# GNN layer with residual norm: spacer instructions, last edge batch on the tensor engine, and buffer reuse in the node phase

A Trainium2 kernel in raw Bass, reviewed for correctness before it was run.

## The reference

~~~python
import numpy as np
import jax
import jax.numpy as jnp
def _softmax(x, axis=-1):
    return jax.nn.softmax(x, axis=axis)
def _gelu(x):
    return jax.nn.gelu(x, approximate=True)
def _silu(x):
    return jax.nn.silu(x)
def _sigmoid(x):
    return jax.nn.sigmoid(x)
def _layernorm(x, axis=-1, eps=1e-05):
    m = jnp.mean(x, axis=axis, keepdims=True)
    v = jnp.var(x, axis=axis, keepdims=True)
    return (x - m) / jnp.sqrt(v + eps)
def _scatter_add(tgt, idx, src, axis=0):
    return tgt.at[idx].add(src)
def _segment_sum(src, seg, n):
    return jax.ops.segment_sum(src, seg, n)
kernel_name = 'mk_gnn_resnorm_d1_gnn_r64_a62aba'
def setup_inputs(seed: int=0):
    np.random.seed(seed)
    _w = jnp.asarray
    def _rec_inputs():
        import jax
        import jax.numpy as jnp
        _gk = jax.random.key(seed)
        x = -0.0003713 + 1 * jax.random.normal(jax.random.fold_in(_gk, 1), (100000, 128), jnp.float32)
        src = jax.random.randint(jax.random.fold_in(_gk, 2), (50000,), 0, 100000, jnp.int32)
        dst = jnp.minimum((100000 * jax.random.uniform(jax.random.fold_in(_gk, 3), (50000,)) ** 2.0).astype(jnp.int32), 99999)
        _o = jnp.argsort(dst, stable=True)
        src = src[_o]
        dst = dst[_o]
        edge_attr_64 = 0.000155561 + 1.00019 * jax.random.normal(jax.random.fold_in(_gk, 11), (50000, 64), jnp.float32)
        return (x, src, dst, edge_attr_64)
    x, src, dst, edge_attr_64 = _rec_inputs()
    def _L0_gnn_setup():
        import jax, jax.numpy as jnp
        import numpy as np
        N, E, D, ED = (100000, 9375, 128, 64)
        RMS_EPS = 1.1920929e-07
        DEG_POWER = 0.5
        key = jax.random.key(seed)
        ks = jax.random.split(key, 12)
        s = 0.05
        return {'x': jax.random.normal(ks[0], (N, D), jnp.float32), 'edge_index': jax.random.randint(ks[1], (2, E), 0, N, jnp.int32), 'edge_attr': jax.random.normal(ks[2], (E, ED), jnp.float32), 'W1n': jax.random.normal(ks[3], (D, D), jnp.float32) * s, 'b1n': jnp.zeros((D,), jnp.float32), 'W2n': jax.random.normal(ks[4], (D, D), jnp.float32) * s, 'b2n': jnp.zeros((D,), jnp.float32), 'W1e': jax.random.normal(ks[5], (ED, D), jnp.float32) * s, 'b1e': jnp.zeros((D,), jnp.float32), 'W2e': jax.random.normal(ks[6], (D, D), jnp.float32) * s, 'b2e': jnp.zeros((D,), jnp.float32), 'gin_eps': jnp.float32(0.0), 'rms_w': jnp.ones((D,), jnp.float32)}
    _L0_gnn_all = _L0_gnn_setup()
    _L0_gnn_in = {k: v for k, v in _L0_gnn_all.items() if k in ('W1n', 'b1n', 'W2n', 'b2n', 'W1e', 'b1e', 'W2e', 'b2e', 'gin_eps', 'rms_w')}
    del _L0_gnn_all
    return {'x': x, 'src': src, 'dst': dst, 'edge_attr_64': edge_attr_64, 'L0_gnn_W1n': _L0_gnn_in['W1n'], 'L0_gnn_b1n': _L0_gnn_in['b1n'], 'L0_gnn_W2n': _L0_gnn_in['W2n'], 'L0_gnn_b2n': _L0_gnn_in['b2n'], 'L0_gnn_W1e': _L0_gnn_in['W1e'], 'L0_gnn_b1e': _L0_gnn_in['b1e'], 'L0_gnn_W2e': _L0_gnn_in['W2e'], 'L0_gnn_b2e': _L0_gnn_in['b2e'], 'L0_gnn_gin_eps': _L0_gnn_in['gin_eps'], 'L0_gnn_rms_w': _L0_gnn_in['rms_w']}
def reference(x, src, dst, edge_attr_64, L0_gnn_W1n, L0_gnn_b1n, L0_gnn_W2n, L0_gnn_b2n, L0_gnn_W1e, L0_gnn_b1e, L0_gnn_W2e, L0_gnn_b2e, L0_gnn_gin_eps, L0_gnn_rms_w):
    import jax
    import jax.numpy as jnp
    def _L0_gnn_ref(x, edge_index, edge_attr, W1n, b1n, W2n, b2n, W1e, b1e, W2e, b2e, gin_eps, rms_w):
        import jax, jax.numpy as jnp
        import numpy as np
        N, E, D, ED = (100000, 9375, 128, 64)
        RMS_EPS = 1.1920929e-07
        DEG_POWER = 0.5
        src, dst = (edge_index[0], edge_index[1])
        n = x.shape[0]
        deg = jnp.maximum(jnp.zeros((n,), x.dtype).at[dst].add(1.0), 1.0)
        edge_weight = (deg[src] * deg[dst]) ** (-DEG_POWER)
        edge_msg = jax.nn.relu(edge_attr @ W1e + b1e) @ W2e + b2e
        messages = (x[src] + edge_msg) * edge_weight[:, None]
        agg = jax.ops.segment_sum(messages, dst, num_segments=n)
        combined = (1.0 + gin_eps) * x + agg
        h = jax.nn.relu(combined @ W1n + b1n) @ W2n + b2n
        out = h + x
        out = out * jax.lax.rsqrt(jnp.mean(out * out, axis=-1, keepdims=True) + RMS_EPS) * rms_w
        return out
    edge_index = jnp.stack([src, dst])
    x = _layernorm(x + _L0_gnn_ref(x, edge_index, edge_attr_64, L0_gnn_W1n, L0_gnn_b1n, L0_gnn_W2n, L0_gnn_b2n, L0_gnn_W1e, L0_gnn_b1e, L0_gnn_W2e, L0_gnn_b2e, L0_gnn_gin_eps, L0_gnn_rms_w), axis=-1)
    return x
_drawn_inputs = setup_inputs
def setup_inputs(seed=0):
    import zlib
    import numpy as np
    out = dict(_drawn_inputs(seed))
    spreads = {'L0_gnn_b1n': (0.0, 0.413),
     'L0_gnn_b2n': (0.0, 0.1),
     'L0_gnn_b1e': (0.0, 2.0),
     'L0_gnn_b2e': (0.0, 2.0),
     'L0_gnn_rms_w': (1.0, 0.2)}
    factors = {'edge_attr_64': 6.833, 'L0_gnn_W1e': 6.826, 'L0_gnn_W2e': 5.415}
    for name, (base, spread) in spreads.items():
        noise = np.random.default_rng([zlib.crc32(name.encode()), seed]).standard_normal(out[name].shape)
        drawn = base * np.exp(spread * noise) if base else spread * noise
        out[name] = jnp.asarray(drawn.astype(out[name].dtype))
    for name, factor in factors.items():
        out[name] = (out[name] * factor).astype(out[name].dtype)
    return out
~~~

## The kernel before

This version failed with a semaphore race:

~~~text
SemaphoreRace: PE (I-2737) waits for semaphore $128 ea_in1 >= 784, which can be met by SP (I-136) (incremented it to 784) and also by SP (I-137) (incremented it to 800): on hardware the wait may pass after either.
~~~

~~~python
import concourse.bass as bass
from concourse import mybir
from contextlib import ExitStack
class Count:
    def __init__(self, i, per, base):
        self.i, self.per, self.base = i, per, base
    def __add__(self, k):
        return Count(self.i, self.per, self.base + k)
    def __sub__(self, k):
        return Count(self.i, self.per, self.base - k)
    def __mul__(self, k):
        return Count(self.i, self.per * k, self.base * k)
    def __floordiv__(self, k):
        assert self.per % k == 0
        return Count(self.i, self.per // k, self.base // k)
    def value(self):
        return self.i * self.per + self.base if self.base >= 0 else self.i * self.per - -self.base
def build(nc, x, src, dst, edge_attr, W1n, b1n, W2n, b2n, W1e, b1e, W2e, b2e, gin_eps, rms_w, out):
    f32 = mybir.dt.float32
    bf16 = mybir.dt.bfloat16
    f16 = mybir.dt.float16
    i32 = mybir.dt.int32
    ALU = mybir.AluOpType
    ACT = mybir.ActivationFunctionType
    P = 128
    N, D = x.shape
    E, ED = edge_attr.shape
    RMS_EPS = 1.1920929e-07
    LN_EPS = 1e-05
    TB = 4
    W = TB * P
    TILES = -(-E // P)
    BATCHES = -(-TILES // TB)
    BATCHES += BATCHES % 2
    FULL = E // P
    REST = E - FULL * P
    CH = TB
    assert BATCHES * TB <= CH * P and FULL // P == CH - 1
    NO_NODE = 2 * N
    SKIP = 1000000.0
    HIGH = -(-N // P)
    HIGH += HIGH % 2
    HCH = -(-HIGH // P)
    NPP = N // P
    NREM = N - NPP * P
    BN = 8
    BLOCKS = -(-(NPP + 1) // BN)
    LASTC = NPP - (BLOCKS - 1) * BN
    assert 0 < LASTC < BN
    STEPS = 2 * BLOCKS
    XR = 4
    agg_d = nc.dram_tensor("agg_scratch", (N, D), f32)
    tab_d = nc.dram_tensor("rsqrt_degree_scratch", (HCH * P * P, 1), f32)
    seg_d = nc.dram_tensor("segment_number_scratch", (CH * P * P,), bf16)
    agg_rows = agg_d[:, :]
    tab_rows = tab_d[:, :]
    with ExitStack() as ctx:
        def sb(name, shape, dt=f32):
            return ctx.enter_context(nc.sbuf_tensor(name, shape, dt))
        def sem(name):
            return ctx.enter_context(nc.semaphore(name))
        def sems(name, n):
            return [sem(f"{name}{i}") for i in range(n)]
        ident = sb("ident", [P, P])
        iota_i = sb("iota_i", [P, HIGH], i32)
        iota_h = sb("iota_h", [P, HIGH], f16)
        gidx_i = sb("gidx_i", [P, CH, P], i32)
        gidx = sb("gidx", [P, CH, P])
        ones = sb("ones", [P, P])
        ones_b = sb("ones_b", [P, P], bf16)
        zeros = sb("zeros", [P, 4096])
        w1e = sb("w1e", [ED, D])
        w2e = sb("w2e", [D, D])
        w1n = sb("w1n", [D, D])
        w2n = sb("w2n", [D, D])
        b1e_c = sb("b1e_c", [D, 1])
        b1n_c = sb("b1n_c", [D, 1])
        rms_b = sb("rms_b", [P, D])
        eps1 = sb("eps1", [P, 1])
        bias_f = sb("bias_f", [P, 2, D])
        bias_r = sb("bias_r", [P, 2, D])
        bias_s = sb("bias_s", [P, 2, D])
        bias_p = sb("bias_p", [P, 2, D], bf16)
        bias = sb("bias", [P, 2, TB, D], bf16)
        src_r = sb("src_r", [P, CH, P], i32)
        dst_r = sb("dst_r", [P, CH, P], i32)
        nxt_r = sb("nxt_r", [P, CH, P], i32)
        prv_r = sb("prv_r", [P, CH, P], i32)
        hi_r = sb("hi_r", [P, CH, P], i32)
        lo_r = sb("lo_r", [P, CH, P], i32)
        SRC, SCAT, SEG, RDEG, HI, LO = range(6)
        rows = [sb(f"rows{k}", [P, CH, P]) for k in range(6)]
        cols = [sb(f"cols{k}", [P, CH * P]) for k in range(6)]
        dst_f = sb("dst_f", [P, CH, P])
        nxt_f = sb("nxt_f", [P, CH, P])
        prv_f = sb("prv_f", [P, CH, P])
        new_f = sb("new_f", [P, CH, P])
        fst_f = sb("fst_f", [P, CH, P])
        seg_b = sb("seg_b", [P, CH, P], bf16)
        open_row = sb("open_row", [1, CH * P + 1])
        open_in = sb("open_in", [1, CH * P])
        open_col = sb("open_col", [P, CH])
        oh_hi = sb("oh_hi", [P, 2, TB, HIGH], f16)
        oh_lo = sb("oh_lo", [P, 2, TB, P], f16)
        cnt = sb("cnt", [P, HCH * P])
        tab = sb("tab", [P, HCH * P])
        gat_i = sb("gat_i", [P, 2, TB], i32)
        sca_i = sb("sca_i", [P, 2, TB], i32)
        rdg = sb("rdg", [P, 2, TB])
        ea = sb("ea", [P, 2, TB, ED])
        segq = sb("segq", [P, 2, W], bf16)
        xs = sb("xs", [P, 2, TB, D])
        ds = sb("ds", [P, 2, TB])
        eaT = sb("eaT", [ED, 2, W])
        he = sb("he", [P, 2, W])
        msg = sb("msg", [P, 2, TB, D])
        same = sb("same", [P, 2, TB, P])
        carry = sb("carry", [P, 2, TB, P])
        sums = sb("sums", [P, 2, D])
        scaled = sb("scaled", [P, 2, TB, D])
        xn = sb("xn", [P, XR, BN, D])
        ag = sb("ag", [P, XR, BN, D])
        on = sb("on", [P, 2, BN, D])
        comb = sb("comb", [P, 2, TB, D])
        cT = sb("cT", [P, 2, W])
        hn = sb("hn", [P, 2, W])
        res = sb("res", [P, 2, TB, D])
        rw = sb("rw", [P, 2, TB, D])
        yn = sb("yn", [P, 2, TB, D])
        junk = sb("junk", [P, D])
        ssq = sb("ssq", [P, 2, TB])
        rin = sb("rin", [P, 2, TB])
        rrt = sb("rrt", [P, 2, TB])
        st6 = sb("st6", [P, 2, TB, 6])
        mv = sb("mv", [P, 2, TB, 2])
        vin = sb("vin", [P, 2, TB])
        vrt = sb("vrt", [P, 2, TB])
        ps = [ctx.enter_context(nc.psum_tensor(f"bank{i}", [P, 512], f32)) for i in range(8)]
        zero_set = sem("zero_set")
        consts = sem("consts")
        ident_s = sem("ident_s")
        pads_set = sem("pads_set")
        rows_in = sem("rows_in")
        wts_in = sem("wts_in")
        agg_zeroed = sem("agg_zeroed")
        dchain = sem("dchain")
        achain = sem("achain")
        pchain = sem("pchain")
        lasts_ready = sem("lasts_ready")
        lasts_turned = sem("lasts_turned")
        open_scanned = sem("open_scanned")
        open_turned = sem("open_turned")
        len_ready = sem("len_ready")
        rdeg_ready = sem("rdeg_ready")
        rows_ready = sem("rows_ready")
        cols_turned = sem("cols_turned")
        cols_ready = sem("cols_ready")
        seg_out = sem("seg_out")
        onehot = sem("onehot")
        counted = sem("counted")
        cnt_ready = sem("cnt_ready")
        cnt_turned = sem("cnt_turned")
        tab_inv = sem("tab_inv")
        tab_ready = sem("tab_ready")
        tab_out = sem("tab_out")
        ea_in = sems("ea_in", 2)
        segq_in = sems("segq_in", 2)
        xs_in = sems("xs_in", 2)
        ds_in = sems("ds_in", 2)
        scattered = sems("scattered", 2)
        gidx_ready = sem("gidx_ready")
        sidx_ready = sem("sidx_ready")
        eaT_done = sem("eaT_done")
        eaT_ready = sem("eaT_ready")
        h_done = sem("h_done")
        h_ready = sem("h_ready")
        m_done = sem("m_done")
        msg_ready = sem("msg_ready")
        masks_ready = sem("masks_ready")
        tile_summed = sem("tile_summed")
        sums_ready = sem("sums_ready")
        scaled_ready = sem("scaled_ready")
        xn_in = sems("xn_in", XR)
        ag_in = sems("ag_in", XR)
        out_sent = sems("out_sent", 2)
        xe_ready = sem("xe_ready")
        comb_ready = sem("comb_ready")
        cT_done = sem("cT_done")
        cT_ready = sem("cT_ready")
        hn_done = sem("hn_done")
        hn_ready = sem("hn_ready")
        o_done = sem("o_done")
        res_ready = sem("res_ready")
        rw_ready = sem("rw_ready")
        ssq_ready = sem("ssq_ready")
        rin_ready = sem("rin_ready")
        rrt_ready = sem("rrt_ready")
        y_ready = sem("y_ready")
        vin_ready = sem("vin_ready")
        vrt_ready = sem("vrt_ready")
        fin_ready = sem("fin_ready")
        dve_a = sem("dve_a")
        dve_b = sem("dve_b")
        dve_c = sem("dve_c")
        dve_d = sem("dve_d")
        block = ctx.enter_context(nc.Block())
        def at(n):
            return n.value() if isinstance(n, Count) else n
        def need(eng, s, value):
            if not (isinstance(value, int) and value <= 0):
                eng.wait_ge(s, at(value))
        def apart(eng, spare):
            eng.reg_add(spare, spare, 1)
        def run(eng, total, unroll, step, tail=0, head=1, peel=0):
            rounds = total // unroll - peel
            for n in range(head * unroll):
                step(n, n % unroll)
            with eng.Fori(head, rounds) as i:
                for u in range(unroll):
                    step(Count(i, unroll, u), u)
            for n in range(rounds * unroll, total + tail):
                step(n, n % unroll)
        def live(n, total):
            return not isinstance(n, int) or 0 <= n < total
        def block_loads(B):
            return (B // XR + 1 + (isinstance(B, int) and B == BLOCKS - 1)) * 16
        ZERO_COLS = 32
        ZERO_DMAS = -(-NPP // ZERO_COLS) + 1
        ROW_DMAS = 13
        def index_rows(eng, tile, a, off):
            lo = 1 if off < 0 else 0
            n = 0
            if off < 0:
                eng.dma_start(tile[0:1, 0, 1:P], a[0:P - 1].rearrange("(o c) -> o c", o=1)).then_inc(rows_in, 16)
                eng.dma_start(tile[1:P, 0, :], a[P + off:P * P + off].rearrange("(p c) -> p c", c=P)).then_inc(rows_in, 16)
                n += 2
            span = P * P * (CH - 1)
            eng.dma_start(tile[:, lo:CH - 1, :],
                          a[lo * P * P + off:span + off].rearrange("(k p c) -> p k c", p=P, c=P)).then_inc(rows_in, 16)
            more = FULL - P * (CH - 1)
            eng.dma_start(tile[0:more, CH - 1, :],
                          a[span + off:FULL * P + off].rearrange("(p c) -> p c", c=P)).then_inc(rows_in, 16)
            eng.dma_start(tile[more:more + 1, CH - 1, 0:REST - off],
                          a[FULL * P + off:E].rearrange("(o c) -> o c", o=1)).then_inc(rows_in, 16)
            return n + 3
        x_main = x[0:NPP * P, :].rearrange("(p i) d -> p i d", p=P)
        ag_main = agg_d[0:NPP * P, :].rearrange("(p i) d -> p i d", p=P)
        out_main = out[0:NPP * P, :].rearrange("(p i) d -> p i d", p=P)
        @block.sync
        def _(sp):
            spare = sp.alloc_register("sp_spare")
            sp.reg_mov(spare, 0)
            sp.wait_ge(pads_set, 4)
            sent = 0
            for tile, a, off in ((dst_r, dst, 0), (nxt_r, dst, 1), (prv_r, dst, -1), (src_r, src, 0)):
                sent += index_rows(sp, tile, a, off)
            assert 16 * sent == 16 * (ROW_DMAS + 1)
            for o, i in ((w1e[:, :], W1e), (w2e[:, :], W2e), (w1n[:, :], W1n), (w2n[:, :], W2n),
                         (b1e_c[:, :], b1e.rearrange("(p o) -> p o", o=1)),
                         (b1n_c[:, :], b1n.rearrange("(p o) -> p o", o=1)),
                         (rms_b[:, :], rms_w.rearrange("(o d) -> o d", o=1).partition_broadcast(P)),
                         (eps1[:, :], gin_eps.rearrange("(o d) -> o d", o=1).partition_broadcast(P)),
                         (bias_f[:, 0, :], b2e.rearrange("(o d) -> o d", o=1).partition_broadcast(P)),
                         (bias_f[:, 1, :], b2n.rearrange("(o d) -> o d", o=1).partition_broadcast(P))):
                sp.dma_start(o, i).then_inc(wts_in, 16)
            sp.wait_ge(rows_ready, 1)
            sp.dma_start(seg_d[:].rearrange("(k p c) -> p k c", p=P, c=P), seg_b[:, :, :]).then_inc(seg_out, 16)
            sp.wait_ge(seg_out, 16)
            def edge_loads(b, u):
                s = u % 2
                need(sp, eaT_done, b - 1)
                apart(sp, spare)
                if isinstance(b, int) and b * W + W > E:
                    whole = FULL - b * TB
                    sp.dma_start(ea[:, s, 0:whole, :],
                                 edge_attr[b * W:FULL * P, :].rearrange("(j p) d -> p j d", p=P)).then_inc(ea_in[s], 16)
                    sp.dma_start(ea[0:REST, s, whole, :], edge_attr[FULL * P:E, :]).then_inc(ea_in[s], 16)
                else:
                    sp.dma_start(ea[:, s, :, :],
                                 edge_attr[bass.ds(at(b * W), W), :].rearrange("(j p) d -> p j d", p=P)).then_inc(ea_in[s], 16)
                need(sp, masks_ready, b - 1)
                apart(sp, spare)
                sp.dma_start(segq[:, s, :],
                             seg_d[bass.ds(at(b * W), W)].rearrange("(o c) -> o c", o=1).partition_broadcast(P)
                             ).then_inc(segq_in[s], 16)
            run(sp, BATCHES, 2, edge_loads, peel=1)
            for s in range(2):
                sp.wait_ge(scattered[s], 16 * TB * (BATCHES // 2))
            def node_block(B, u):
                s = u % XR
                if live(B - 5, BLOCKS):
                    o = (u - 5) % 2
                    need(sp, fin_ready, (B - 5) * 2 + 2)
                    if isinstance(B, int) and B - 5 == BLOCKS - 1:
                        sp.dma_start(out_main[:, (B - 5) * BN:NPP, :], on[:, o, 0:LASTC, :]).then_inc(out_sent[o], 16)
                        sp.dma_start(out[NPP * P:N, :], on[0:NREM, o, LASTC, :]).then_inc(out_sent[o], 16)
                    else:
                        sp.dma_start(out_main[:, bass.ds(at((B - 5) * BN), BN), :], on[:, o, :, :]).then_inc(out_sent[o], 16)
                if live(B, BLOCKS):
                    need(sp, y_ready, B * 2 - (2 * XR - 2))
                    need(sp, comb_ready, B * 2 - (2 * XR - 2))
                    for t, d, view, s_in in ((xn, x, x_main, xn_in), (ag, agg_d, ag_main, ag_in)):
                        if isinstance(B, int) and B == BLOCKS - 1:
                            sp.dma_start(t[:, s, 0:LASTC, :], view[:, B * BN:NPP, :]).then_inc(s_in[s], 16)
                            sp.dma_start(t[0:NREM, s, LASTC, :], d[NPP * P:N, :]).then_inc(s_in[s], 16)
                        else:
                            sp.dma_start(t[:, s, :, :], view[:, bass.ds(at(B * BN), BN), :]).then_inc(s_in[s], 16)
            run(sp, BLOCKS, XR, node_block, tail=5, head=2)
            for o in range(2):
                blocks = len(range(o, BLOCKS, 2))
                sp.wait_ge(out_sent[o], 16 * (blocks + int((BLOCKS - 1) % 2 == o)))
        @block.gpsimd
        def _(pool):
            spare = pool.alloc_register("pool_spare")
            pool.reg_mov(spare, 0)
            pool.memset(zeros[:, :], 0.0).then_inc(zero_set, 1)
            for t, v in ((dst_r, NO_NODE), (nxt_r, NO_NODE), (prv_r, NO_NODE), (src_r, 0)):
                pool.memset(t[:, :, :], v).then_inc(pads_set, 1)
            pool.memset(ident[:, :], 0.0).then_inc(pchain, 1)
            pool.wait_ge(pchain, 1)
            pool.affine_select(out=ident[:, :], in_=ident[:, :], compare_op=ALU.not_equal, fill=1.0, base=0,
                               pattern=[[-1, P]], channel_multiplier=1).then_inc(ident_s, 1)
            pool.iota(iota_i[:, :], pattern=[[1, HIGH]], base=0, channel_multiplier=0).then_inc(consts, 1)
            pool.iota(gidx_i[:, :, :], pattern=[[P * P, CH], [1, P]], base=0, channel_multiplier=P).then_inc(consts, 1)
            pool.memset(ones[:, :], 1.0).then_inc(consts, 1)
            pool.memset(ones_b[:, :], 1.0).then_inc(consts, 1)
            pool.memset(cnt[:, :], 0.0).then_inc(consts, 1)
            pool.memset(ea[:, :, :, :], 0.0).then_inc(consts, 1)
            def gathers(b, u):
                s = u % 2
                if live(b, BATCHES):
                    pool.wait_ge(gidx_ready, at(b + 1))
                    need(pool, msg_ready, b - 1)
                    apart(pool, spare)
                    for j in range(TB):
                        pool.indirect_dma_start(out=xs[:, s, j, :], out_offset=None, in_=x,
                                                in_offset=bass.IndirectOffsetOnAxis(ap=gat_i[:, s, j:j + 1], axis=0)
                                                ).then_inc(xs_in[s], 16)
                    if isinstance(b, int) and b == 0:
                        pool.wait_ge(tab_out, 16)
                    need(pool, masks_ready, b - 1)
                    apart(pool, spare)
                    for j in range(TB):
                        pool.indirect_dma_start(out=ds[:, s, j:j + 1], out_offset=None, in_=tab_rows,
                                                in_offset=bass.IndirectOffsetOnAxis(ap=gat_i[:, s, j:j + 1], axis=0)
                                                ).then_inc(ds_in[s], 16)
                c = b - 2
                if live(c, BATCHES):
                    if isinstance(c, int) and c == 0:
                        pool.wait_ge(agg_zeroed, ZERO_DMAS * 16)
                    pool.wait_ge(sidx_ready, at(c + 1))
                    for j in range(TB):
                        pool.wait_ge(scaled_ready, at(c * TB + j + 1))
                        apart(pool, spare)
                        pool.indirect_dma_start(out=agg_rows,
                                                out_offset=bass.IndirectOffsetOnAxis(ap=sca_i[:, s, j:j + 1], axis=0),
                                                in_=scaled[:, s, j, :], in_offset=None,
                                                bounds_check=N - 1, oob_is_err=False).then_inc(scattered[s], 16)
            run(pool, BATCHES, 2, gathers, tail=2)
            def node_step(n, u):
                if live(n, STEPS):
                    s, xsl, h = u % 2, (u // 2) % XR, (u % 2) * TB
                    B = (n) // 2
                    loads = block_loads(B)
                    pool.wait_ge(xn_in[xsl], at(loads))
                    pool.wait_ge(ag_in[xsl], at(loads))
                    need(pool, cT_done, n - 1)
                    apart(pool, spare)
                    pool.tensor_scalar(comb[:, s, :, :], xn[:, xsl, h:h + TB, :], eps1[:, 0:1], None,
                                       ALU.mult).then_inc(xe_ready, 1)
                    pool.wait_ge(xe_ready, at(n + 1))
                    pool.tensor_tensor(comb[:, s, :, :], comb[:, s, :, :], ag[:, xsl, h:h + TB, :],
                                       ALU.add).then_inc(comb_ready, 1)
                m, s = n - 3, (u - 3) % 2
                if live(m, STEPS):
                    pool.wait_ge(res_ready, at(m + 1))
                    need(pool, y_ready, m - 1)
                    pool.tensor_tensor(rw[:, s, :, :], res[:, s, :, :],
                                       rms_b[:, :].unsqueeze(1).to_broadcast([P, TB, D]), ALU.mult).then_inc(rw_ready, 1)
            run(pool, STEPS, 2 * XR, node_step, tail=3)
        @block.scalar
        def _(act):
            act.wait_ge(zero_set, 1)
            for c in range(0, NPP, ZERO_COLS):
                w = min(ZERO_COLS, NPP - c)
                act.dma_start(ag_main[:, c:c + w, :],
                              zeros[:, 0:w * D].rearrange("p (i d) -> p i d", d=D)).then_inc(agg_zeroed, 16)
            act.dma_start(agg_d[NPP * P:N, :], zeros[0:NREM, 0:D]).then_inc(agg_zeroed, 16)
            act.wait_ge(len_ready, 1)
            act.activation(rows[RDEG][:, :, :], rows[RDEG][:, :, :], ACT.Sqrt).then_inc(rdeg_ready, 1)
            for k in range(6):
                act.wait_ge(cols_turned, k + 1)
                act.activation(cols[k][:, :], ps[4 + k % 2][:, :], ACT.Copy).then_inc(cols_ready, 1)
            act.wait_ge(tab_inv, 1)
            act.activation(tab[:, :], tab[:, :], ACT.Sqrt).then_inc(tab_ready, 1)
            act.wait_ge(tab_ready, 1)
            act.dma_start(tab_d[:, :].rearrange("(c p l) o -> p c (l o)", p=P, l=P),
                          tab[:, :].rearrange("p (c l) -> p c l", l=P)).then_inc(tab_out, 16)
            def tile_out(b, u, j):
                s = u % 2
                t = b * TB + j
                act.wait_ge(tile_summed, at(t + 1))
                act.activation(sums[:, j % 2, :], ps[6 + j % 2][:, 0:D], ACT.Copy).then_inc(sums_ready, 1)
                if j == 0:
                    act.wait_ge(sidx_ready, at(b + 1))
                    need(act, scattered[s], b // 2 * 16 * TB)
                act.activation(scaled[:, s, j, :], ps[6 + j % 2][:, 0:D], ACT.Copy,
                               scale=rdg[:, s, j:j + 1]).then_inc(scaled_ready, 1)
            def edge_step(b, u):
                s = u % 2
                if live(b, BATCHES):
                    act.wait_ge(eaT_done, at(b + 1))
                    need(act, h_done, b - 1)
                    act.activation(eaT[:, s, :], ps[2][0:ED, :], ACT.Copy).then_inc(eaT_ready, 1)
                if live(b - 1, BATCHES):
                    tile_out(b - 1, u - 1, 0)
                if live(b, BATCHES):
                    act.wait_ge(h_done, at(b + 1))
                    need(act, m_done, b - 1)
                    act.activation(he[:, s, :], ps[3][:, :], ACT.Relu, bias=b1e_c[:, 0:1]).then_inc(h_ready, 1)
                if live(b - 1, BATCHES):
                    for j in range(1, TB):
                        tile_out(b - 1, u - 1, j)
            act.wait_ge(wts_in, 160)
            run(act, BATCHES, 2, edge_step, tail=1)
            def node_step(n, u):
                s = u % 2
                if live(n, STEPS):
                    act.wait_ge(cT_done, at(n + 1))
                    need(act, hn_done, n - 1)
                    act.activation(cT[:, s, :], ps[s][:, :], ACT.Copy).then_inc(cT_ready, 1)
                m, s = n - 1, (u - 1) % 2
                if live(m, STEPS):
                    act.wait_ge(hn_done, at(m + 1))
                    need(act, o_done, m - 1)
                    act.activation(hn[:, s, :], ps[2 + s][:, :], ACT.Relu, bias=b1n_c[:, 0:1]).then_inc(hn_ready, 1)
                m, s = n - 3, (u - 3) % 2
                if live(m, STEPS):
                    act.wait_ge(res_ready, at(m + 1))
                    need(act, rin_ready, m - 1)
                    for j in range(TB):
                        act.activation(junk[:, :], res[:, s, j, :], ACT.Square,
                                       accum_out=ssq[:, s, j:j + 1]).then_inc(ssq_ready, 1)
                m, s = n - 4, (u - 4) % 2
                if live(m, STEPS):
                    act.wait_ge(rin_ready, at(m + 1))
                    need(act, y_ready, m - 1)
                    act.activation(rrt[:, s, :], rin[:, s, :], ACT.Sqrt).then_inc(rrt_ready, 1)
                m, s = n - 5, (u - 5) % 2
                if live(m, STEPS):
                    act.wait_ge(vin_ready, at(m + 1))
                    need(act, fin_ready, m - 1)
                    act.activation(vrt[:, s, :], vin[:, s, :], ACT.Sqrt).then_inc(vrt_ready, 1)
            run(act, STEPS, 2 * XR, node_step, tail=6)
        @block.vector
        def _(dve):
            spare = dve.alloc_register("dve_spare")
            dve.reg_mov(spare, 0)
            done = [0]
            def link(ins):
                done[0] += 1
                ins.then_inc(dchain, 1)
                dve.wait_ge(dchain, done[0])
            dve.wait_ge(consts, 6)
            dve.tensor_copy(iota_h[:, :], iota_i[:, :])
            link(dve.tensor_copy(gidx[:, :, :], gidx_i[:, :, :]))
            dve.wait_ge(rows_in, 16 * (ROW_DMAS + 1))
            dve.tensor_copy(dst_f[:, :, :], dst_r[:, :, :])
            dve.tensor_copy(nxt_f[:, :, :], nxt_r[:, :, :])
            dve.tensor_scalar(hi_r[:, :, :], dst_r[:, :, :], 7, None, ALU.arith_shift_right)
            dve.tensor_scalar(lo_r[:, :, :], dst_r[:, :, :], P - 1, None, ALU.bitwise_and)
            dve.tensor_copy(rows[SRC][:, :, :], src_r[:, :, :])
            link(dve.tensor_copy(prv_f[:, :, :], prv_r[:, :, :]))
            dve.tensor_copy(rows[HI][:, :, :], hi_r[:, :, :])
            dve.tensor_copy(rows[LO][:, :, :], lo_r[:, :, :])
            dve.tensor_tensor(nxt_f[:, :, :], dst_f[:, :, :], nxt_f[:, :, :], ALU.is_equal)
            link(dve.tensor_tensor(new_f[:, :, :], dst_f[:, :, :], prv_f[:, :, :], ALU.not_equal))
            dve.scalar_tensor_tensor(rows[SCAT][:, :, :], nxt_f[:, :, :], SKIP, dst_f[:, :, :], ALU.mult, ALU.add)
            link(dve.scalar_tensor_tensor(fst_f[:, :, :], gidx[:, :, :], 1.0, new_f[:, :, :], ALU.add, ALU.mult))
            for k in range(CH):
                dve.tensor_tensor_scan(rows[SEG][:, k, :], ones[:, :], new_f[:, k, :], 0.0, ALU.mult, ALU.add)
                last = dve.tensor_tensor_scan(prv_f[:, k, :], ones[:, :], fst_f[:, k, :], 0.0, ALU.mult, ALU.max)
            link(last)
            last = dve.tensor_copy(seg_b[:, :, :], rows[SEG][:, :, :])
            dve.tensor_copy(open_col[:, :], prv_f[:, :, P - 1]).then_inc(lasts_ready, 1)
            link(last)
            dve.memset(open_row[:, 0:1], 0.0)
            dve.wait_ge(lasts_turned, 1)
            link(dve.tensor_copy(open_in[:, :], ps[4][0:1, :]))
            link(dve.tensor_tensor_scan(open_row[:, 1:CH * P + 1], open_in[:, :], open_in[:, :], 0.0,
                                        ALU.max, ALU.max))
            dve.sem_inc(open_scanned, 1)
            dve.wait_ge(open_turned, 1)
            link(dve.tensor_copy(open_col[:, :], ps[5][:, 0:CH]))
            for k in range(CH):
                last = dve.tensor_scalar(fst_f[:, k, :], prv_f[:, k, :], open_col[:, k:k + 1], None, ALU.max)
            link(last)
            link(dve.scalar_tensor_tensor(new_f[:, :, :], fst_f[:, :, :], -1.0, gidx[:, :, :], ALU.mult, ALU.add))
            link(dve.tensor_scalar(new_f[:, :, :], new_f[:, :, :], 2.0, None, ALU.add))
            dve.reciprocal(rows[RDEG][:, :, :], new_f[:, :, :]).then_inc(len_ready, 1)
            dve.sem_inc(rows_ready, 1)
            dve.wait_ge(wts_in, 160)
            link(dve.tensor_scalar(eps1[:, :], eps1[:, :], 1.0, None, ALU.add))
            dve.wait_ge(ident_s, 1)
            for k in range(3):
                link(dve.tensor_copy(bias_p[:, :, :], bias_f[:, :, :]))
                link(dve.tensor_copy(bias_r[:, :, :], bias_p[:, :, :]))
                if k == 0:
                    link(dve.tensor_scalar(bias_s[:, :, :], bias_r[:, :, :], ident[:, k:k + 1], None, ALU.mult))
                else:
                    link(dve.scalar_tensor_tensor(bias_s[:, :, :], bias_r[:, :, :], ident[:, k:k + 1],
                                                  bias_s[:, :, :], ALU.mult, ALU.add))
                link(dve.tensor_tensor(bias_f[:, :, :], bias_f[:, :, :], bias_r[:, :, :], ALU.subtract))
            for j in range(TB):
                last = dve.tensor_copy(bias[:, :, j, :], bias_s[:, :, :])
            link(last)
            dve.wait_ge(cols_ready, 6)
            def count_step(b, u):
                s = u % 2
                need(dve, counted, b - 1)
                for j in range(TB):
                    dve.tensor_scalar(oh_hi[:, s, j, :], iota_h[:, :], cols[HI][:, bass.ds(at(b * TB + j), 1)], None,
                                      ALU.is_equal)
                    dve.tensor_scalar(oh_lo[:, s, j, :], iota_h[:, 0:P], cols[LO][:, bass.ds(at(b * TB + j), 1)], None,
                                      ALU.is_equal).then_inc(onehot, 1)
            run(dve, BATCHES, 2, count_step)
            dve.wait_ge(counted, BATCHES)
            dve.tensor_copy(cnt[:, 0:512], ps[0][:, :])
            dve.tensor_copy(cnt[:, 512:HIGH], ps[1][:, 0:HIGH - 512]).then_inc(cnt_ready, 1)
            dve.wait_ge(cnt_turned, 1)
            dve.tensor_scalar(tab[:, 0:512], ps[4][:, :], 1.0, None, ALU.max)
            link(dve.tensor_scalar(tab[:, 512:HCH * P], ps[5][:, 0:HCH * P - 512], 1.0, None, ALU.max))
            dve.reciprocal(tab[:, :], tab[:, :]).then_inc(tab_inv, 1)
            def gather_indices(b, u):
                dve.tensor_copy(gat_i[:, u % 2, :], cols[SRC][:, bass.ds(at(b * TB), TB)]).then_inc(gidx_ready, 1)
            def edge_step(b, u):
                s = u % 2
                if live(b + 1, BATCHES):
                    need(dve, xs_in[1 - s], (b + 1) // 2 * 16 * TB)
                    need(dve, ds_in[1 - s], (b + 1) // 2 * 16 * TB)
                    gather_indices(b + 1, u + 1)
                need(dve, scattered[s], b // 2 * 16 * TB)
                dve.tensor_copy(sca_i[:, s, :], cols[SCAT][:, bass.ds(at(b * TB), TB)])
                dve.tensor_copy(rdg[:, s, :], cols[RDEG][:, bass.ds(at(b * TB), TB)]).then_inc(sidx_ready, 1)
                dve.wait_ge(segq_in[s], at((b // 2 + 1) * 16))
                need(dve, tile_summed, (b - 1) * TB)
                dve.tensor_scalar(carry[:, s, :, :].rearrange("p j c -> p (j c)"), segq[:, s, :], 0.0,
                                  ident[:, P - 1:P], ALU.is_equal, ALU.mult)
                dve.wait_ge(ds_in[s], at((b // 2 + 1) * 16 * TB))
                for j in range(TB):
                    last = dve.tensor_scalar(same[:, s, j, :], segq[:, s, j * P:(j + 1) * P],
                                             cols[SEG][:, bass.ds(at(b * TB + j), 1)], ds[:, s, j:j + 1],
                                             ALU.is_equal, ALU.mult)
                last.then_inc(masks_ready, 1)
                dve.wait_ge(xs_in[s], at((b // 2 + 1) * 16 * TB))
                dve.wait_ge(m_done, at(b + 1))
                dve.tensor_tensor(msg[:, s, :, :].rearrange("p j d -> p (j d)"), ps[4 + s][:, :],
                                  xs[:, s, :, :].rearrange("p j d -> p (j d)"), ALU.add).then_inc(msg_ready, 1)
            gather_indices(0, 0)
            run(dve, BATCHES, 2, edge_step, peel=1)
            def node_step(n, u):
                m, s = n - 4, (u - 4) % 2
                if live(m, STEPS):
                    dve.wait_ge(ssq_ready, at(m * TB + TB))
                    need(dve, rrt_ready, m - 1)
                    dve.tensor_scalar(rin[:, s, :], ssq[:, s, :], 1.0 / D, RMS_EPS, ALU.mult, ALU.add
                                      ).then_inc(dve_a, 1)
                    dve.wait_ge(dve_a, at(m + 1))
                    dve.reciprocal(rin[:, s, :], rin[:, s, :]).then_inc(rin_ready, 1)
                m, s = n - 2, (u - 2) % 2
                if live(m, STEPS):
                    xsl, h = ((u - 2) // 2) % XR, ((u - 2) % 2) * TB
                    dve.wait_ge(o_done, at(m + 1))
                    need(dve, ssq_ready, (m - 1) * TB)
                    need(dve, rw_ready, m - 1)
                    dve.tensor_tensor(res[:, s, :, :].rearrange("p j d -> p (j d)"), ps[4 + s][:, :],
                                      xn[:, xsl, h:h + TB, :].rearrange("p j d -> p (j d)"),
                                      ALU.add).then_inc(res_ready, 1)
                m, s = n - 5, (u - 5) % 2
                if live(m, STEPS):
                    xsl, h = ((u - 5) // 2) % XR, ((u - 5) % 2) * TB
                    dve.wait_ge(rrt_ready, at(m + 1))
                    dve.wait_ge(rw_ready, at(m + 1))
                    for j in range(TB):
                        last = dve.scalar_tensor_tensor(yn[:, s, j, :], rw[:, s, j, :], rrt[:, s, j:j + 1],
                                                        xn[:, xsl, h + j, :], ALU.mult, ALU.add)
                    last.then_inc(y_ready, 1)
                    dve.wait_ge(y_ready, at(m + 1))
                    for j in range(TB):
                        last = dve.bn_stats(st6[:, s, j, :], yn[:, s, j, :])
                    last.then_inc(dve_b, 1)
                    dve.wait_ge(dve_b, at(m + 1))
                    apart(dve, spare)
                    for j in range(TB):
                        last = dve.bn_aggr(mv[:, s, j, :], st6[:, s, j, :])
                    last.then_inc(dve_c, 1)
                    dve.wait_ge(dve_c, at(m + 1))
                    need(dve, vrt_ready, m - 1)
                    dve.tensor_scalar(vin[:, s, :], mv[:, s, :, 1], LN_EPS, None, ALU.add).then_inc(dve_d, 1)
                    dve.wait_ge(dve_d, at(m + 1))
                    dve.reciprocal(vin[:, s, :], vin[:, s, :]).then_inc(vin_ready, 1)
                m, s = n - 6, (u - 6) % 2
                if live(m, STEPS):
                    B = (m) // 2
                    o, h = ((u - 6) // 2) % 2, ((u - 6) % 2) * TB
                    dve.wait_ge(vrt_ready, at(m + 1))
                    if (u - 6) % 2 == 0:
                        need(dve, out_sent[o], B // 2 * 16)
                    for j in range(TB):
                        last = dve.tensor_scalar(on[:, o, h + j, :], yn[:, s, j, :], mv[:, s, j, 0:1],
                                                 vrt[:, s, j:j + 1], ALU.subtract, ALU.mult)
                    last.then_inc(fin_ready, 1)
            run(dve, STEPS, 2 * XR, node_step, tail=6)
        @block.tensor
        def _(pe):
            spare = pe.alloc_register("pe_spare")
            pe.reg_mov(spare, 0)
            pe.wait_ge(ident_s, 1)
            pe.wait_ge(consts, 6)
            pe.wait_ge(lasts_ready, 1)
            for k in range(CH):
                last = pe.transpose(ps[4][0:1, k * P:(k + 1) * P], open_col[:, k:k + 1], ident[:, :])
            last.then_inc(lasts_turned, 1)
            pe.wait_ge(open_scanned, 1)
            for k in range(CH):
                last = pe.transpose(ps[5][:, k:k + 1], open_row[0:1, k * P:(k + 1) * P], ident[0:1, 0:1])
            last.then_inc(open_turned, 1)
            pe.wait_ge(rows_ready, 1)
            pe.wait_ge(rdeg_ready, 1)
            for k in range(6):
                need(pe, cols_ready, k - 1)
                for c in range(CH):
                    last = pe.transpose(ps[4 + k % 2][:, c * P:(c + 1) * P], rows[k][:, c, :], ident[:, :])
                last.then_inc(cols_turned, 1)
            def count_step(b, u):
                s = u % 2
                for j in range(TB):
                    pe.wait_ge(onehot, at(b * TB + j + 1))
                    first = isinstance(b, int) and b == 0 and j == 0
                    end = isinstance(b, int) and b == BATCHES - 1 and j == TB - 1
                    pe.matmul(ps[0][:, :], oh_lo[:, s, j, :], oh_hi[:, s, j, 0:512], start=first, stop=end)
                    last = pe.matmul(ps[1][:, 0:HIGH - 512], oh_lo[:, s, j, :], oh_hi[:, s, j, 512:HIGH],
                                     start=first, stop=end)
                last.then_inc(counted, 1)
            run(pe, BATCHES, 2, count_step, peel=1)
            pe.wait_ge(cnt_ready, 1)
            pe.wait_ge(cols_ready, 6)
            for c in range(HCH):
                last = pe.transpose(ps[4 + c // 4][:, (c % 4) * P:(c % 4 + 1) * P], cnt[:, c * P:(c + 1) * P],
                                    ident[:, :])
            last.then_inc(cnt_turned, 1)
            pe.wait_ge(wts_in, 160)
            pe.wait_ge(tab_inv, 1)
            def tile_sum(b, u, j):
                s = u % 2
                t = b * TB + j
                if j == 0:
                    pe.wait_ge(msg_ready, at(b + 1))
                    pe.wait_ge(masks_ready, at(b + 1))
                need(pe, scaled_ready, t - 1)
                first = isinstance(t, int) and t == 0
                last = pe.matmul(ps[6 + j % 2][:, 0:D], same[:, s, j, :], msg[:, s, j, :], start=True, stop=first)
                if not first:
                    pe.wait_ge(sums_ready, at(t))
                    last = pe.matmul(ps[6 + j % 2][:, 0:D], carry[:, s, j, :], sums[:, (j - 1) % 2, :],
                                     start=False, stop=True)
                last.then_inc(tile_summed, 1)
            def edge_step(b, u):
                s = u % 2
                if live(b, BATCHES):
                    loads = (b // 2 + 1) * 16 + (16 if isinstance(b, int) and b * W + W > E else 0)
                    pe.wait_ge(ea_in[s], at(loads))
                    need(pe, eaT_ready, b)
                    apart(pe, spare)
                    for j in range(TB):
                        last = pe.transpose(ps[2][0:ED, j * P:(j + 1) * P], ea[:, s, j, :], ident[:, :])
                    last.then_inc(eaT_done, 1)
                if live(b - 1, BATCHES):
                    tile_sum(b - 1, u - 1, 0)
                if live(b, BATCHES):
                    pe.wait_ge(eaT_ready, at(b + 1))
                    need(pe, h_ready, b)
                    pe.matmul(ps[3][:, :], w1e[:, :], eaT[:, s, :], start=True, stop=True).then_inc(h_done, 1)
                if live(b - 1, BATCHES):
                    tile_sum(b - 1, u - 1, 1)
                if live(b, BATCHES):
                    need(pe, msg_ready, b - 1)
                    pe.matmul(ps[4 + s][:, :], ones_b[:, :], bias[:, 0, :, :].rearrange("p j d -> p (j d)"),
                              start=True, stop=False)
                    pe.wait_ge(h_ready, at(b + 1))
                    for j in range(TB):
                        last = pe.matmul(ps[4 + s][:, j * P:(j + 1) * P], he[:, s, j * P:(j + 1) * P], w2e[:, :],
                                         start=False, stop=j == TB - 1)
                    last.then_inc(m_done, 1)
                if live(b - 1, BATCHES):
                    tile_sum(b - 1, u - 1, 2)
                    tile_sum(b - 1, u - 1, 3)
            run(pe, BATCHES, 2, edge_step, tail=1)
            def node_step(n, u):
                s = u % 2
                if live(n, STEPS):
                    pe.wait_ge(comb_ready, at(n + 1))
                    need(pe, cT_ready, n - 1)
                    for j in range(TB):
                        last = pe.transpose(ps[s][:, j * P:(j + 1) * P], comb[:, s, j, :], ident[:, :])
                    last.then_inc(cT_done, 1)
                m, s = n - 1, (u - 1) % 2
                if live(m, STEPS):
                    pe.wait_ge(cT_ready, at(m + 1))
                    need(pe, hn_ready, m - 1)
                    pe.matmul(ps[2 + s][:, :], w1n[:, :], cT[:, s, :], start=True, stop=True).then_inc(hn_done, 1)
                m, s = n - 2, (u - 2) % 2
                if live(m, STEPS):
                    need(pe, res_ready, m - 1)
                    pe.matmul(ps[4 + s][:, :], ones_b[:, :], bias[:, 1, :, :].rearrange("p j d -> p (j d)"),
                              start=True, stop=False)
                    pe.wait_ge(hn_ready, at(m + 1))
                    for j in range(TB):
                        last = pe.matmul(ps[4 + s][:, j * P:(j + 1) * P], hn[:, s, j * P:(j + 1) * P], w2n[:, :],
                                         start=False, stop=j == TB - 1)
                    last.then_inc(o_done, 1)
            run(pe, STEPS, 2 * XR, node_step, tail=2)
_INS = ['x', 'src', 'dst', 'edge_attr_64', 'L0_gnn_W1n', 'L0_gnn_b1n', 'L0_gnn_W2n', 'L0_gnn_b2n', 'L0_gnn_W1e',
        'L0_gnn_b1e', 'L0_gnn_W2e', 'L0_gnn_b2e', 'L0_gnn_gin_eps', 'L0_gnn_rms_w']
def kernel(**inputs):
    import numpy as _np
    import concourse.bacc as _bacc
    from concourse import mybir as _mybir
    from concourse.bass_utils import run_bass_kernel_spmd as _run
    nc = _bacc.Bacc("TRN2", target_bir_lowering=False, num_devices=1)
    arrays, args = {}, []
    for name in _INS:
        a = _np.asarray(inputs[name])
        a = _np.ascontiguousarray(a.reshape(a.shape or (1,)))
        arrays[f"in_{name}"] = a
        args.append(nc.dram_tensor(f"in_{name}", a.shape, _mybir.dt.from_np(a.dtype), kind="ExternalInput").ap())
    out = nc.dram_tensor("out_0", arrays["in_x"].shape, _mybir.dt.float32, kind="ExternalOutput").ap()
    build(nc, *args, out)
    r = _run(nc, [arrays], core_ids=[0])
    return r.results[0]["out_0"]
~~~

## The change

The last edge batch arrives in two DMAs, so the tensor engine's edge loop now leaves its final round unrolled and waits for the full count of that batch. The spacer between waits and the instructions after them becomes a semaphore increment instead of a register add. In the node phase each Square gets its own scratch slice, and the normalised-sum buffer `yn` is rewritten only after its previous use has finished. The arithmetic is unchanged.

~~~diff
--- before.py
+++ after.py
@@ -126,9 +126,9 @@
         hn = sb("hn", [P, 2, W])
         res = sb("res", [P, 2, TB, D])
         rw = sb("rw", [P, 2, TB, D])
         yn = sb("yn", [P, 2, TB, D])
-        junk = sb("junk", [P, D])
+        squares = sb("squares", [P, 2, TB, D])
         ssq = sb("ssq", [P, 2, TB])
         rin = sb("rin", [P, 2, TB])
         rrt = sb("rrt", [P, 2, TB])
         st6 = sb("st6", [P, 2, TB, 6])
@@ -198,8 +198,12 @@
         y_ready = sem("y_ready")
         vin_ready = sem("vin_ready")
         vrt_ready = sem("vrt_ready")
         fin_ready = sem("fin_ready")
+        sp_passed = sem("sp_passed")
+        pool_passed = sem("pool_passed")
+        dve_passed = sem("dve_passed")
+        pe_passed = sem("pe_passed")
         dve_a = sem("dve_a")
         dve_b = sem("dve_b")
         dve_c = sem("dve_c")
         dve_d = sem("dve_d")
@@ -208,10 +212,10 @@
             return n.value() if isinstance(n, Count) else n
         def need(eng, s, value):
             if not (isinstance(value, int) and value <= 0):
                 eng.wait_ge(s, at(value))
-        def apart(eng, spare):
-            eng.reg_add(spare, spare, 1)
+        def apart(eng, passed):
+            eng.sem_inc(passed, 1)
         def run(eng, total, unroll, step, tail=0, head=1, peel=0):
             rounds = total // unroll - peel
             for n in range(head * unroll):
                 step(n, n % unroll)
@@ -247,10 +251,8 @@
         ag_main = agg_d[0:NPP * P, :].rearrange("(p i) d -> p i d", p=P)
         out_main = out[0:NPP * P, :].rearrange("(p i) d -> p i d", p=P)
         @block.sync
         def _(sp):
-            spare = sp.alloc_register("sp_spare")
-            sp.reg_mov(spare, 0)
             sp.wait_ge(pads_set, 4)
             sent = 0
             for tile, a, off in ((dst_r, dst, 0), (nxt_r, dst, 1), (prv_r, dst, -1), (src_r, src, 0)):
                 sent += index_rows(sp, tile, a, off)
@@ -268,9 +270,9 @@
             sp.wait_ge(seg_out, 16)
             def edge_loads(b, u):
                 s = u % 2
                 need(sp, eaT_done, b - 1)
-                apart(sp, spare)
+                apart(sp, sp_passed)
                 if isinstance(b, int) and b * W + W > E:
                     whole = FULL - b * TB
                     sp.dma_start(ea[:, s, 0:whole, :],
                                  edge_attr[b * W:FULL * P, :].rearrange("(j p) d -> p j d", p=P)).then_inc(ea_in[s], 16)
@@ -278,9 +280,9 @@
                 else:
                     sp.dma_start(ea[:, s, :, :],
                                  edge_attr[bass.ds(at(b * W), W), :].rearrange("(j p) d -> p j d", p=P)).then_inc(ea_in[s], 16)
                 need(sp, masks_ready, b - 1)
-                apart(sp, spare)
+                apart(sp, sp_passed)
                 sp.dma_start(segq[:, s, :],
                              seg_d[bass.ds(at(b * W), W)].rearrange("(o c) -> o c", o=1).partition_broadcast(P)
                              ).then_inc(segq_in[s], 16)
             run(sp, BATCHES, 2, edge_loads, peel=1)
@@ -310,10 +312,8 @@
                 blocks = len(range(o, BLOCKS, 2))
                 sp.wait_ge(out_sent[o], 16 * (blocks + int((BLOCKS - 1) % 2 == o)))
         @block.gpsimd
         def _(pool):
-            spare = pool.alloc_register("pool_spare")
-            pool.reg_mov(spare, 0)
             pool.memset(zeros[:, :], 0.0).then_inc(zero_set, 1)
             for t, v in ((dst_r, NO_NODE), (nxt_r, NO_NODE), (prv_r, NO_NODE), (src_r, 0)):
                 pool.memset(t[:, :, :], v).then_inc(pads_set, 1)
             pool.memset(ident[:, :], 0.0).then_inc(pchain, 1)
@@ -330,17 +330,17 @@
                 s = u % 2
                 if live(b, BATCHES):
                     pool.wait_ge(gidx_ready, at(b + 1))
                     need(pool, msg_ready, b - 1)
-                    apart(pool, spare)
+                    apart(pool, pool_passed)
                     for j in range(TB):
                         pool.indirect_dma_start(out=xs[:, s, j, :], out_offset=None, in_=x,
                                                 in_offset=bass.IndirectOffsetOnAxis(ap=gat_i[:, s, j:j + 1], axis=0)
                                                 ).then_inc(xs_in[s], 16)
                     if isinstance(b, int) and b == 0:
                         pool.wait_ge(tab_out, 16)
                     need(pool, masks_ready, b - 1)
-                    apart(pool, spare)
+                    apart(pool, pool_passed)
                     for j in range(TB):
                         pool.indirect_dma_start(out=ds[:, s, j:j + 1], out_offset=None, in_=tab_rows,
                                                 in_offset=bass.IndirectOffsetOnAxis(ap=gat_i[:, s, j:j + 1], axis=0)
                                                 ).then_inc(ds_in[s], 16)
@@ -350,9 +350,9 @@
                         pool.wait_ge(agg_zeroed, ZERO_DMAS * 16)
                     pool.wait_ge(sidx_ready, at(c + 1))
                     for j in range(TB):
                         pool.wait_ge(scaled_ready, at(c * TB + j + 1))
-                        apart(pool, spare)
+                        apart(pool, pool_passed)
                         pool.indirect_dma_start(out=agg_rows,
                                                 out_offset=bass.IndirectOffsetOnAxis(ap=sca_i[:, s, j:j + 1], axis=0),
                                                 in_=scaled[:, s, j, :], in_offset=None,
                                                 bounds_check=N - 1, oob_is_err=False).then_inc(scattered[s], 16)
@@ -364,9 +364,9 @@
                     loads = block_loads(B)
                     pool.wait_ge(xn_in[xsl], at(loads))
                     pool.wait_ge(ag_in[xsl], at(loads))
                     need(pool, cT_done, n - 1)
-                    apart(pool, spare)
+                    apart(pool, pool_passed)
                     pool.tensor_scalar(comb[:, s, :, :], xn[:, xsl, h:h + TB, :], eps1[:, 0:1], None,
                                        ALU.mult).then_inc(xe_ready, 1)
                     pool.wait_ge(xe_ready, at(n + 1))
                     pool.tensor_tensor(comb[:, s, :, :], comb[:, s, :, :], ag[:, xsl, h:h + TB, :],
@@ -438,9 +438,9 @@
                 if live(m, STEPS):
                     act.wait_ge(res_ready, at(m + 1))
                     need(act, rin_ready, m - 1)
                     for j in range(TB):
-                        act.activation(junk[:, :], res[:, s, j, :], ACT.Square,
+                        act.activation(squares[:, s, j, :], res[:, s, j, :], ACT.Square,
                                        accum_out=ssq[:, s, j:j + 1]).then_inc(ssq_ready, 1)
                 m, s = n - 4, (u - 4) % 2
                 if live(m, STEPS):
                     act.wait_ge(rin_ready, at(m + 1))
@@ -453,10 +453,8 @@
                     act.activation(vrt[:, s, :], vin[:, s, :], ACT.Sqrt).then_inc(vrt_ready, 1)
             run(act, STEPS, 2 * XR, node_step, tail=6)
         @block.vector
         def _(dve):
-            spare = dve.alloc_register("dve_spare")
-            dve.reg_mov(spare, 0)
             done = [0]
             def link(ins):
                 done[0] += 1
                 ins.then_inc(dchain, 1)
@@ -580,8 +578,9 @@
                 if live(m, STEPS):
                     xsl, h = ((u - 5) // 2) % XR, ((u - 5) % 2) * TB
                     dve.wait_ge(rrt_ready, at(m + 1))
                     dve.wait_ge(rw_ready, at(m + 1))
+                    need(dve, fin_ready, m - 1)
                     for j in range(TB):
                         last = dve.scalar_tensor_tensor(yn[:, s, j, :], rw[:, s, j, :], rrt[:, s, j:j + 1],
                                                         xn[:, xsl, h + j, :], ALU.mult, ALU.add)
                     last.then_inc(y_ready, 1)
@@ -589,9 +588,9 @@
                     for j in range(TB):
                         last = dve.bn_stats(st6[:, s, j, :], yn[:, s, j, :])
                     last.then_inc(dve_b, 1)
                     dve.wait_ge(dve_b, at(m + 1))
-                    apart(dve, spare)
+                    apart(dve, dve_passed)
                     for j in range(TB):
                         last = dve.bn_aggr(mv[:, s, j, :], st6[:, s, j, :])
                     last.then_inc(dve_c, 1)
                     dve.wait_ge(dve_c, at(m + 1))
@@ -612,10 +611,8 @@
                     last.then_inc(fin_ready, 1)
             run(dve, STEPS, 2 * XR, node_step, tail=6)
         @block.tensor
         def _(pe):
-            spare = pe.alloc_register("pe_spare")
-            pe.reg_mov(spare, 0)
             pe.wait_ge(ident_s, 1)
             pe.wait_ge(consts, 6)
             pe.wait_ge(lasts_ready, 1)
             for k in range(CH):
@@ -670,9 +667,9 @@
                 if live(b, BATCHES):
                     loads = (b // 2 + 1) * 16 + (16 if isinstance(b, int) and b * W + W > E else 0)
                     pe.wait_ge(ea_in[s], at(loads))
                     need(pe, eaT_ready, b)
-                    apart(pe, spare)
+                    apart(pe, pe_passed)
                     for j in range(TB):
                         last = pe.transpose(ps[2][0:ED, j * P:(j + 1) * P], ea[:, s, j, :], ident[:, :])
                     last.then_inc(eaT_done, 1)
                 if live(b - 1, BATCHES):
@@ -694,9 +691,9 @@
                     last.then_inc(m_done, 1)
                 if live(b - 1, BATCHES):
                     tile_sum(b - 1, u - 1, 2)
                     tile_sum(b - 1, u - 1, 3)
-            run(pe, BATCHES, 2, edge_step, tail=1)
+            run(pe, BATCHES, 2, edge_step, tail=1, peel=1)
             def node_step(n, u):
                 s = u % 2
                 if live(n, STEPS):
                     pe.wait_ge(comb_ready, at(n + 1))
~~~

## The check

The check is the build for the chip, then a run in the instruction-level simulator with its race detector on. The run must end, and the outputs must be finite and agree with the reference within bounds. The ways it can end:

A. it passes
B. a data race: two accesses to the same memory (SBUF, PSUM or DRAM) that nothing orders, a PSUM bank conflict among them
C. a semaphore race: a wait that different increments can meet, or an increment or clear that is not ordered with a wait and can change what the wait sees
D. deadlock or hang: instructions wait on each other for ever, whether the build finds the cycle, the simulator stops, or the run times out
E. NaN or inf turns up in an output or on the way
F. wrong values: finite, but they differ from the reference by more than the check allows
G. a read of memory that was never written or still holds another tile's data, or an access out of bounds
H. the build refuses the kernel: no space, an operand or instruction that the hardware rules do not allow, or a check of the builder such as low-precision accumulation
I. the chip stops the program with an error

## The review, before the run

Constants: 98 batches, 98 node blocks, 196 node steps, `FULL` = 390, `REST` = 80, `LASTC` = 5, `NREM` = 32.

**The reported fault.** With `peel=1`, PE runs batches 0–1 statically, 2–95 in the loop and 96–98 statically. Batch 97 is now an int, so `loads` = 49·16 + 16 = 800, matching SP's two DMAs. SP issues batch 97 only after `eaT_done` ≥ 96, so PE has already passed its 768 wait. Closed.

**Spacers.** No engine waits on the four `*_passed` semaphores. Pool reaches 784 and SP 196. 83 semaphores are allocated, and `ea_in1` at $128 puts the first at $100, so the count fits in 256.

**Space.** The tensors sum to 212,596 bytes per partition with `squares`. The Trainium skill's SBUF page gives about 208 KiB usable (224 KiB less 16 KiB of descriptor scratch), which is 212,992. Rounding each tensor to 32 bytes gives 212,736. It fits, but only barely; a coarser alignment would not.

**Node phase, checked safe.**
- `squares` and `ssq`: reuse at m waits `rin_ready` ≥ m-1, which follows DVE's wait on the older Squares.
- `yn` and `mv`: `need(dve, fin_ready, m - 1)` covers the reads of step m-2. That increment comes from the previous trip, so there is no deadlock.
- `st6`, `rin`, `vin`, `rrt`, `vrt`, `res`, `rw`, `comb`, `cT`, `hn`: each write waits for the reader two steps back.
- `xn`/`ag` ring: reload waits `y_ready` and `comb_ready` ≥ 2B-6, exactly the steps of block B-4.
- `xn_in` and `ag_in` for block 97: 24 loads + 2 = 416, and pool steps 194–195 are static. `out_sent` ends at 784 and 800.
- Banks 0–5 pass from edge to node use after `cnt_ready`, `eaT_ready`, `h_ready` and `msg_ready`.
- The last block's unused columns hold old finite data and are never stored.

**Numerics.** Segment length, carry row, three-part bf16 bias, one-hot counts and both norms match the reference.

**Least trusted: zeroing of `agg_d`.** ACT issues 26 DMAs that write zeros over the whole scratch tensor, each with `then_inc(agg_zeroed, 16)`. The only wait on that semaphore is in `gathers`, under `if isinstance(c, int) and c == 0`, where `c = b - 2`.

Pool runs `run(pool, BATCHES, 2, gathers, tail=2)` with the default `head=1`, so before the loop only b = 0 and b = 1 are ints. They give c = -2 and -1, which are not live. At b = 2 the loop passes a `Count`, and `Count.__sub__` returns a `Count`. The `isinstance` test is false, so the wait is never emitted. The static trips 98 and 99 give c = 96 and 97, so it is not emitted there either.

No other line waits on `agg_zeroed`. `tab_out` and the ACT-side chains do not cover it, because DMA completion is known only through its own semaphore. The skill's DMA page says nothing orders DMAs across engines or queues except a wait on the completion count.

So the zero writes are unordered against pool's scatters into the same rows. They are equally unordered against SP's direct loads `view[:, bass.ds(at(B * BN), BN), :]` of `ag_main`. SP waits for `scattered`, which says nothing about the zeros.

The earlier run stopped at a semaphore race in batch 97 without naming this. The node-phase loads of `agg_d` are plain DMAs, and the run should now reach them. Values may well be right in simulated time, since the zeros start early. The remedy is an unconditional `wait_ge(agg_zeroed, ZERO_DMAS * 16)` before pool's loop.

Chances: A 0.23, B 0.58, C 0.04, D 0.02, E 0.01, F 0.03, G 0.02, H 0.06, I 0.01.

Forecast: B

## The result

The version passed the check.

## Why

**The last edge batch.** This is the fault the earlier run named. SP's `run(..., peel=1)` makes batch 97 static, and there it raises `ea_in[1]` twice, to 784 and 800. The old PE loop saw batch 97 as a `Count`, so it asked for 784. PE now has `run(pe, BATCHES, 2, edge_step, tail=1, peel=1)`: trips 0–1 are static, 2–95 loop and 96–98 are static. For 97 `loads` is 49·16 + 16 = 800, which needs both DMAs. The earlier version, whose PE edge loop lacked `peel=1`, gave the printed message; no run leaves `peel=1` out of the new version alone.

**The zeroing of `agg_d`.** The guard `if isinstance(c, int) and c == 0` never holds, since c = 0 belongs to a loop trip where `c` is a `Count`. No wait on `agg_zeroed` is emitted, yet the check passed.

There is another chain:
- ACT issues the 26 zero DMAs first and the `tab_out` DMA later, on the same queue.
- Pool runs `pool.wait_ge(tab_out, 16)` at static b = 0, before any scatter.
- SP reads `agg_d` only after waiting on `scattered`.

The Trainium skill's DMA page says each engine's completion increment lands only after every earlier write from that SDMA engine. The `tab_out` copy has 128 as the outer dimension on both sides, so by that page it runs on all 16 engines. By the same page its full count then covers the zero writes too. A `tab_out` copy on fewer engines, or from another issuer before the zeros, would lose this cover (not run).

**`yn` and `mv`.** `need(dve, fin_ready, m - 1)` holds step m's write until the final subtraction of m-2 has completed. That instruction was issued one trip earlier, so the wait can be met. Asking for `m` instead would wait on step m-1, issued later in the same DVE trip, and hang (not run).

**`squares`.** Each slice is reused two steps later. ACT first waits `rin_ready` ≥ m-1, and DVE raised that only after `ssq_ready` showed the older Squares complete. With the single `junk` buffer, the four Squares of a step wrote the same bytes with no wait between them. The earlier run reported an edge-phase wait and shows no verdict on this.

**Split last node block.** Block 97 uses ring slot 1 with 24·16 + 32 = 416. SP trips 96–102 and pool steps 192–198 are static, so `block_loads` sees an int and adds the second load.

**Space and spacers.** The build accepted the allocation. Nothing waits on the four `*_passed` semaphores.

**Not settled.** No run shows whether the race detector accepts the zeroing through `tab_out`, through queue order in general, or because it does not compare these DRAM accesses. No run separates the spacer change, `squares` or the `yn` wait from the PE peel, so it is not shown that each was needed.

## On a chip

On a chip the zeroing of `agg_d` has no wait of its own; it rests on the DMA page's rule that a completion increment follows all earlier writes of its SDMA engine, and on `tab_out` using all 16 engines, which that page's rule for k gives for this code. A pass in the simulator does not show that ordering on silicon. The same page tells kernel authors to wait on the first DMA's own semaphore, so the wait on `agg_zeroed` should be restored.

## The review in hindsight

The forecast was B, and the version passed. The review read the dead guard correctly: no wait on `agg_zeroed` is emitted.

The step that the DMA page does not support is "`tab_out` and the ACT-side chains do not cover it, because DMA completion is known only through its own semaphore." It assumed that a later DMA's semaphore can say nothing about earlier ones. The case the DMA page gives against completion in issue order is a later DMA that uses fewer engines than the earlier one. The same passage says the increment follows every earlier write from its engine. What the detector compares is not settled, so this step is not shown to be why the forecast missed, and the unconditional wait the review proposed remains sound advice.

Three facts in the code, read with that rule, point to the cover before any run. The zero DMAs precede the `tab_out` copy in ACT's stream. That copy spans 128 partitions, hence 16 engines. Pool's wait on `tab_out` sits under `b == 0`, which, unlike `c == 0`, is reached by a static trip and so is emitted.

The review was right on the peeled batch count, the `yn` wait, the `squares` reuse, the static last block and the tight but sufficient SBUF space.

## What to carry to other kernels

When a guard such as `isinstance(c, int) and c == 0` drops a wait, restore the wait. To judge the code as it stands, check for another chain before calling a race: whether the consumer waits for the full count of a later DMA from the same issuer, and on how many engines that DMA runs. Such cover is accidental and changes with the issuer, order or shape of that later DMA, so it is no substitute for the wait. When one trip of a loop issues an extra DMA on a semaphore, peel that trip on the waiting engine as well and ask for the full count.
